# Moving the expert-bias high/low split earlier on ScalarE and GpSimd, with a new wait and a filler between scatters

A Trainium2 kernel in raw Bass, reviewed for correctness before it was run.

## The reference

~~~python
import numpy as np
import jax
import jax.numpy as jnp
def _softmax(x, axis=-1):
    return jax.nn.softmax(x, axis=axis)
def _gelu(x):
    return jax.nn.gelu(x, approximate=True)
def _silu(x):
    return jax.nn.silu(x)
def _sigmoid(x):
    return jax.nn.sigmoid(x)
def _layernorm(x, axis=-1, eps=1e-05):
    m = jnp.mean(x, axis=axis, keepdims=True)
    v = jnp.var(x, axis=axis, keepdims=True)
    return (x - m) / jnp.sqrt(v + eps)
def _scatter_add(tgt, idx, src, axis=0):
    return tgt.at[idx].add(src)
def _segment_sum(src, seg, n):
    return jax.ops.segment_sum(src, seg, n)
kernel_name = 'mk_decoder_postln_d1_seqx_r8_4dee4f'
def setup_inputs(seed: int=0):
    np.random.seed(seed)
    _w = jnp.asarray
    def _rec_inputs():
        import jax
        import jax.numpy as jnp
        _rk = jax.random.key(seed)
        x = -0.0003929 + 0.9999 * jax.random.normal(jax.random.fold_in(_rk, 1), (16, 56, 128), jnp.float32)
        _lenS = 56 - jax.random.randint(jax.random.fold_in(_rk, 7), (16,), 0, max(1, 56 // 4) + 1, jnp.int32)
        _lenS2 = 1500 - jax.random.randint(jax.random.fold_in(_rk, 8), (16,), 0, max(1, 1500 // 4) + 1, jnp.int32)
        _ctx_768P = jax.random.normal(jax.random.fold_in(_rk, 11), (16, 16, 96), jnp.float32)
        _ctx_768c = jax.random.dirichlet(jax.random.fold_in(_rk, 511), 0.3 * jnp.ones((16,), jnp.float32), (16, 1500))
        _ctx_768t = jnp.einsum('bsk,bkd->bsd', _ctx_768c, _ctx_768P)
        _ctx_768t = _ctx_768t * jax.lax.rsqrt(jnp.mean(jnp.square(_ctx_768t)) + 1e-12) * 0.953939
        ctx_768 = -7.36909e-05 + 0.999899 * (_ctx_768t + 0.3 * jax.random.normal(jax.random.fold_in(_rk, 611), (16, 1500, 96), jnp.float32))
        return (x, ctx_768)
    x, ctx_768 = _rec_inputs()
    def _L0_attn_setup():
        import jax, jax.numpy as jnp
        import numpy as np
        B, L, D = (2, 256, 128)
        K, M, A = (32, 4, 4)
        H = D // K
        CK = 4
        TOTAL = 2 * D + K
        def _glorot(k, shape):
            lim = np.sqrt(6.0 / (shape[0] + shape[1]))
            return jax.random.uniform(k, shape, jnp.float32, -lim, lim)
        key = jax.random.key(seed)
        ks = jax.random.split(key, 8)
        grid = np.linspace(-np.pi / 3, np.pi / 3, M, dtype=np.float32)
        theta = np.tile(grid.reshape(1, 1, 1, 1, M), (1, 1, K, H, 1)).astype(np.float32)
        dr = np.geomspace(0.001, 0.1, K - A).astype(np.float32)
        ar = np.geomspace(0.01, 0.1, A).astype(np.float32)
        return {'x': jax.random.normal(ks[0], (B, L, D), jnp.float32), 'in_proj_w': _glorot(ks[1], (D, TOTAL)), 'conv_w': jax.random.normal(ks[2], (CK, 1, TOTAL), jnp.float32) * 0.1, 'conv_b': jnp.zeros((TOTAL,), jnp.float32), 'theta': jnp.asarray(theta), 'decay_slopes': jnp.asarray(np.log(np.exp(dr) - 1.0)), 'anchor_slopes': jnp.asarray(np.log(np.exp(ar) - 1.0)), 'score_scale': jnp.ones((K,), jnp.float32), 'deriv_logits': jnp.asarray([5.0, 0.0, 0.0], jnp.float32), 'norm_scale': jnp.ones((2 * H * M,), jnp.float32), 'W_re': _glorot(ks[3], (H * M, H)), 'W_im': _glorot(ks[4], (H * M, H)), 'out_proj_w': _glorot(ks[5], (D, D))}
    _L0_attn_all = _L0_attn_setup()
    _L0_attn_in = {k: v for k, v in _L0_attn_all.items() if k in ('in_proj_w', 'conv_w', 'conv_b', 'theta', 'decay_slopes', 'anchor_slopes', 'score_scale', 'deriv_logits', 'norm_scale', 'W_re', 'W_im', 'out_proj_w')}
    del _L0_attn_all
    def _L0_xattn_setup():
        import jax, jax.numpy as jnp
        import numpy as np
        IMG_DIM, TXT_DIM, HID = (128, 96, 128)
        B, LQ, LK = (8, 256, 256)
        key = jax.random.key(seed)
        ks = jax.random.split(key, 8)
        s_img = 1.0 / np.sqrt(IMG_DIM)
        s_txt = 1.0 / np.sqrt(TXT_DIM)
        return {'image_features': jax.random.normal(ks[0], (B, LQ, IMG_DIM), jnp.float32), 'text_features': jax.random.normal(ks[1], (B, LK, TXT_DIM), jnp.float32), 'Wq': jax.random.uniform(ks[2], (IMG_DIM, HID), jnp.float32, -s_img, s_img), 'bq': jax.random.uniform(ks[3], (HID,), jnp.float32, -s_img, s_img), 'Wk': jax.random.uniform(ks[4], (TXT_DIM, HID), jnp.float32, -s_txt, s_txt), 'bk': jax.random.uniform(ks[5], (HID,), jnp.float32, -s_txt, s_txt), 'Wv': jax.random.uniform(ks[6], (TXT_DIM, HID), jnp.float32, -s_txt, s_txt), 'bv': jax.random.uniform(ks[7], (HID,), jnp.float32, -s_txt, s_txt)}
    _L0_xattn_all = _L0_xattn_setup()
    _L0_xattn_in = {k: v for k, v in _L0_xattn_all.items() if k in ('Wq', 'bq', 'Wk', 'bk', 'Wv', 'bv')}
    del _L0_xattn_all
    def _L0_ffn_setup():
        import jax, jax.numpy as jnp
        import numpy as np
        B, S, D, F, E = (2, 256, 128, 512, 8)
        LN_EPS = 1e-05
        def _layer_norm(x, gamma, beta):
            mu = jnp.mean(x, axis=-1, keepdims=True)
            var = jnp.mean(jnp.square(x - mu), axis=-1, keepdims=True)
            return (x - mu) * jax.lax.rsqrt(var + LN_EPS) * gamma + beta
        key = jax.random.key(seed)
        ks = jax.random.split(key, 8)
        def xavier(k, shape):
            fan_in, fan_out = (shape[-1], shape[-2])
            a = jnp.sqrt(6.0 / (fan_in + fan_out))
            return jax.random.uniform(k, shape, jnp.float32, -a, a)
        return {'tgt': jax.random.normal(ks[0], (B, S, D), jnp.float32), 'Wr': xavier(ks[1], (E, D)), 'br': jnp.zeros((E,), jnp.float32), 'W1': xavier(ks[2], (E, F, D)), 'b1': jnp.zeros((E, F), jnp.float32), 'W2': xavier(ks[3], (E, D, F)), 'b2': jnp.zeros((E, D), jnp.float32), 'gamma': jnp.ones((D,), jnp.float32), 'beta': jnp.zeros((D,), jnp.float32)}
    _L0_ffn_all = _L0_ffn_setup()
    _L0_ffn_in = {k: v for k, v in _L0_ffn_all.items() if k in ('Wr', 'br', 'W1', 'b1', 'W2', 'b2', 'gamma', 'beta')}
    del _L0_ffn_all
    return {'x': x, 'ctx_768': ctx_768, 'L0_attn_in_proj_w': _L0_attn_in['in_proj_w'], 'L0_attn_conv_w': _L0_attn_in['conv_w'], 'L0_attn_conv_b': _L0_attn_in['conv_b'], 'L0_attn_theta': _L0_attn_in['theta'], 'L0_attn_decay_slopes': _L0_attn_in['decay_slopes'], 'L0_attn_anchor_slopes': _L0_attn_in['anchor_slopes'], 'L0_attn_score_scale': _L0_attn_in['score_scale'], 'L0_attn_deriv_logits': _L0_attn_in['deriv_logits'], 'L0_attn_norm_scale': _L0_attn_in['norm_scale'], 'L0_attn_W_re': _L0_attn_in['W_re'], 'L0_attn_W_im': _L0_attn_in['W_im'], 'L0_attn_out_proj_w': _L0_attn_in['out_proj_w'], 'L0_xattn_Wq': _L0_xattn_in['Wq'], 'L0_xattn_bq': _L0_xattn_in['bq'], 'L0_xattn_Wk': _L0_xattn_in['Wk'], 'L0_xattn_bk': _L0_xattn_in['bk'], 'L0_xattn_Wv': _L0_xattn_in['Wv'], 'L0_xattn_bv': _L0_xattn_in['bv'], 'L0_ffn_Wr': _L0_ffn_in['Wr'], 'L0_ffn_br': _L0_ffn_in['br'], 'L0_ffn_W1': _L0_ffn_in['W1'], 'L0_ffn_b1': _L0_ffn_in['b1'], 'L0_ffn_W2': _L0_ffn_in['W2'], 'L0_ffn_b2': _L0_ffn_in['b2'], 'L0_ffn_gamma': _L0_ffn_in['gamma'], 'L0_ffn_beta': _L0_ffn_in['beta']}
def reference(x, ctx_768, L0_attn_in_proj_w, L0_attn_conv_w, L0_attn_conv_b, L0_attn_theta, L0_attn_decay_slopes, L0_attn_anchor_slopes, L0_attn_score_scale, L0_attn_deriv_logits, L0_attn_norm_scale, L0_attn_W_re, L0_attn_W_im, L0_attn_out_proj_w, L0_xattn_Wq, L0_xattn_bq, L0_xattn_Wk, L0_xattn_bk, L0_xattn_Wv, L0_xattn_bv, L0_ffn_Wr, L0_ffn_br, L0_ffn_W1, L0_ffn_b1, L0_ffn_W2, L0_ffn_b2, L0_ffn_gamma, L0_ffn_beta):
    import jax
    import jax.numpy as jnp
    def _L0_attn_ref(x, in_proj_w, conv_w, conv_b, theta, decay_slopes, anchor_slopes, score_scale, deriv_logits, norm_scale, W_re, W_im, out_proj_w):
        import jax, jax.numpy as jnp
        import numpy as np
        B, L, D = (2, 256, 128)
        K, M, A = (32, 4, 4)
        H = D // K
        CK = 4
        TOTAL = 2 * D + K
        def _glorot(k, shape):
            lim = np.sqrt(6.0 / (shape[0] + shape[1]))
            return jax.random.uniform(k, shape, jnp.float32, -lim, lim)
        b, l, d = x.shape
        z = x @ in_proj_w
        zp = jnp.pad(z, ((0, 0), (CK - 1, 0), (0, 0)))
        z = jax.lax.conv_general_dilated(zp, conv_w, (1,), 'VALID', dimension_numbers=('NWC', 'WIO', 'NWC'), feature_group_count=TOTAL) + conv_b
        x_val = z[..., :D].reshape(b, l, K, H)
        x_gate = jax.nn.silu(z[..., D:2 * D])
        s_raw = z[..., -K:].reshape(b, l, K, 1)
        pos = jnp.arange(l, dtype=jnp.float32)
        d_slopes = jax.nn.softplus(decay_slopes).reshape(1, 1, K - A, 1)
        dist_d = jnp.maximum(jnp.float32(l - 1) - pos, 0.0)[None, :, None, None]
        w_decay = jnp.exp(-d_slopes * dist_d)
        a_slopes = jax.nn.softplus(anchor_slopes).reshape(1, 1, A, 1)
        w_anchor = jnp.exp(-a_slopes * pos[None, :, None, None])
        time_weight = jnp.concatenate([w_decay, w_anchor], axis=2)
        p = jnp.exp(jnp.clip(score_scale[None, None, :, None] * s_raw, -20.0, 20.0))
        x5 = x_val[..., None]
        phi = x5 * theta
        cos_b, sin_b = (jnp.cos(phi), jnp.sin(phi))
        w = jax.nn.softmax(deriv_logits)
        poly = w[0] + w[1] * x5 - w[2] * jnp.square(x5)
        re_m = poly * cos_b
        im_m = poly * sin_b
        p_w = (p * time_weight)[..., None]
        flat = (b, l, K * H * M)
        merged = jnp.concatenate([(p_w * re_m).reshape(flat), (p_w * im_m).reshape(flat), jnp.broadcast_to(p_w, (b, l, K, H, M)).reshape(flat)], axis=-1)
        num_re, num_im, den = jnp.split(jnp.cumsum(merged, axis=1), 3, axis=-1)
        inv_den = 1.0 / jnp.maximum(den, jnp.float32(0.0001))
        re = (num_re * inv_den).reshape(b, l, K, H * M)
        im = (num_im * inv_den).reshape(b, l, K, H * M)
        mean_sq = (jnp.sum(jnp.square(re), -1) + jnp.sum(jnp.square(im), -1)) / (2.0 * H * M)
        rs = jax.lax.rsqrt(mean_sq[..., None] + 1e-05)
        y = re * rs * norm_scale[:H * M] @ W_re + im * rs * norm_scale[H * M:] @ W_im
        y = y.reshape(b, l, D)
        return y * x_gate @ out_proj_w
    def _L0_xattn_ref(image_features, text_features, Wq, bq, Wk, bk, Wv, bv):
        import jax, jax.numpy as jnp
        import numpy as np
        IMG_DIM, TXT_DIM, HID = (128, 96, 128)
        B, LQ, LK = (8, 256, 256)
        query = jnp.einsum('bqi,ih->bqh', image_features, Wq) + bq
        key = jnp.einsum('bkt,th->bkh', text_features, Wk) + bk
        value = jnp.einsum('bkt,th->bkh', text_features, Wv) + bv
        scale = 1.0 / jnp.sqrt(jnp.asarray(HID, query.dtype))
        scores = jnp.einsum('bqh,bkh->bqk', query, key) * scale
        weights = jax.nn.softmax(scores, axis=-1)
        attended = jnp.einsum('bqk,bkh->bqh', weights, value)
        return attended
    def _L0_ffn_ref(tgt, Wr, br, W1, b1, W2, b2, gamma, beta):
        import jax, jax.numpy as jnp
        import numpy as np
        B, S, D, F, E = (2, 256, 128, 512, 8)
        LN_EPS = 1e-05
        def _layer_norm(x, gamma, beta):
            mu = jnp.mean(x, axis=-1, keepdims=True)
            var = jnp.mean(jnp.square(x - mu), axis=-1, keepdims=True)
            return (x - mu) * jax.lax.rsqrt(var + LN_EPS) * gamma + beta
        logits = jnp.einsum('bsd,ed->bse', tgt, Wr) + br
        top_v, top_i = jax.lax.top_k(logits, 2)
        top_w = jax.nn.softmax(top_v, axis=-1)
        n_exp = logits.shape[-1]
        router_w = jnp.sum(jax.nn.one_hot(top_i, n_exp, dtype=top_w.dtype) * top_w[..., None], axis=-2)
        h = jnp.einsum('bsd,efd->bsef', tgt, W1) + b1
        h = jax.nn.relu(h)
        o = jnp.einsum('bsef,edf->bsed', h, W2) + b2
        tgt2 = jnp.einsum('bsed,bse->bsd', o, router_w)
        return _layer_norm(tgt + tgt2, gamma, beta)
    x = _layernorm(x + _L0_attn_ref(x, L0_attn_in_proj_w, L0_attn_conv_w, L0_attn_conv_b, L0_attn_theta, L0_attn_decay_slopes, L0_attn_anchor_slopes, L0_attn_score_scale, L0_attn_deriv_logits, L0_attn_norm_scale, L0_attn_W_re, L0_attn_W_im, L0_attn_out_proj_w), axis=-1)
    x = _layernorm(x + _L0_xattn_ref(x, ctx_768, L0_xattn_Wq, L0_xattn_bq, L0_xattn_Wk, L0_xattn_bk, L0_xattn_Wv, L0_xattn_bv), axis=-1)
    x = _layernorm(x + _L0_ffn_ref(x, L0_ffn_Wr, L0_ffn_br, L0_ffn_W1, L0_ffn_b1, L0_ffn_W2, L0_ffn_b2, L0_ffn_gamma, L0_ffn_beta), axis=-1)
    return x
_drawn_inputs = setup_inputs
def setup_inputs(seed=0):
    import zlib
    import numpy as np
    out = dict(_drawn_inputs(seed))
    spreads = {'L0_attn_conv_b': (0.0, 0.1),
     'L0_attn_score_scale': (1.0, 0.6),
     'L0_attn_norm_scale': (1.0, 0.2),
     'L0_ffn_br': (0.0, 0.1),
     'L0_ffn_b1': (0.0, 0.1),
     'L0_ffn_b2': (0.0, 0.1),
     'L0_ffn_gamma': (1.0, 0.2),
     'L0_ffn_beta': (0.0, 0.1)}
    factors = {'L0_attn_theta': 3.11,
     'L0_attn_decay_slopes': 64.0,
     'L0_attn_anchor_slopes': 64.0,
     'L0_attn_W_im': 3.052,
     'L0_xattn_bq': 8.0,
     'L0_xattn_bk': 64.0}
    for name, (base, spread) in spreads.items():
        noise = np.random.default_rng([zlib.crc32(name.encode()), seed]).standard_normal(out[name].shape)
        drawn = base * np.exp(spread * noise) if base else spread * noise
        out[name] = jnp.asarray(drawn.astype(out[name].dtype))
    for name, factor in factors.items():
        out[name] = (out[name] * factor).astype(out[name].dtype)
    return out
~~~

## The kernel before

This version failed with a data race:

~~~text
RaceCondition: Serialization hazard (Pool instruction with Q7 core 2 reading SBUF partitions 32-47 then Pool instruction with Q7 core 0 reading SBUF partitions 32-47): the earlier instruction completes at semaphore $210 >= 96 and engine Pool has only waited for $210 >= 0 when the current instruction issues; two Q7 cores both reading, or both writing, the same 16 SBUF partitions at the same time can corrupt data and hang the Pool engine (seen on trn2 hardware). Make the Pool engine wait for the earlier instruction's completion before it issues the current one.
Earlier instruction:
I-3893 :  PL DMACopy out=[dt.float32@slots_set:[[130, 7296], [1, 130]]] in=[dt.float32@mix_set+650:[[2688, 112], [1, 130]], dt.int32@slot_i_set+5:[[14, 112], [1, 1]], R[Pool_last_index_3891]] queue=qPoolDynamic mode=Copy oob_is_err=True cce_op=AluOpType.bypass single_packet=False ant_dge_precooked=False  update:S[rows_scattered]+=16
Current instruction:
I-3896 :  PL TensorTensor wait:S[x2_plus_beta_ready]>=5 out=[dt.float16@b1_hl_set+16384:[[512, 8], [1, 512]]] in=[dt.float32@xpad_set+30208:[[944, 8], [1, 512]], dt.float16@b1_hl_set+16384:[[512, 8], [1, 512]]] op=AluOpType.subtract  update:S[expert_bias_low]++1
~~~

Parts that the change does not touch are left out, as marked.

~~~python
from contextlib import ExitStack
from math import log, pi, sqrt
import numpy as np
import concourse.bass as bass
from concourse import mybir
ALU = mybir.AluOpType
ACT = mybir.ActivationFunctionType
AX = mybir.AxisListType
F32 = mybir.dt.float32
F16 = mybir.dt.float16
I32 = mybir.dt.int32
U32 = mybir.dt.uint32
B, L, D = 16, 56, 128
K, H, M = 32, 4, 4
TAPS = 4
SK, DC = 1500, 96
E, F = 8, 512
T = B * L
HALVES = 2
HB = B // HALVES
HW = HB * L
PAIRS = B // 2
PT = 2 * L
PPH = PAIRS // HALVES
GAP = 64
GT = GAP + L
KP, KC = 125, 12
KR = 128
SN = 500
SB = SK // SN
FC = F // 128
WS = 16.0
SLOTS = 3
XP = PAIRS - 1
TS = 128
REGION = -(-XP * PT // TS)
EXTRA = (2 * XP * PT - 2) // TS
TILES = E + EXTRA
ROWS = (E * REGION + 1) * TS
ROW = D + 2
PATTERN = 14
NOWHERE = 1 << 20
BK = 128
BIAS_ROWS = 40
GROUPS = (range(0, 2), range(2, 4), range(4, 5), range(5, 6), range(6, 7))
OB = 4
XB = 3
RAW = 5
HEAD = 5
POOL_SPLITS = 5
SEQUENCE = [("pair", e) for e in range(HEAD)] + [("tile", t) for t in range(TILES)] + [("pair", e) for e in
                                                                                      range(HEAD, E)]
MAGIC = 1.5 * 2.0 ** 23
TURN = 6.283185
LN_EPS = 1e-5
V_DOWN = 20
FIRST = [("w_in", 3 * D), ("conv_b", 3), ("theta", M), ("slope", 1), ("dist", L), ("score_scale", 1), ("deriv", 3),
         ("norm_scale", 2 * M), ("w_ri", 2 * M * H), ("group_of", K)]
SMALL = [("group_mask", D), ("ident", D), ("w_out", D), ("w_qT", D),
         ("b_q", 1), ("w_k", DC + 1), ("w_v", D), ("w_r", E), ("b_r", E), ("gamma", D), ("beta", D), ("iota", E),
         ("dest", 2 * XP), ("region", E), ("extra", EXTRA)]
HALF = [("before", PT), ("ident", 128), ("ones", TS), ("pick", E * TS)]
# ... lines 63 to 79 left out
def decoder_kernel(nc, x_T, x_tok, ctx, ctx_T, first, conv_w, small, half, ones, bias, w_1, w_2, slots, ret, out):
    with ExitStack() as stack:
        def sb(name, shape, dt=F32):
            return stack.enter_context(nc.sbuf_tensor(name, shape, dt))
        def sem(name):
            return stack.enter_context(nc.semaphore(name))
        bank = stack.enter_context(nc.psum_tensor("bank", [128, 8, 512], F32))
# ... lines 87 to 263 left out
        s_half = sem("half_constants_loaded")
        m_wh, m_wl = sem("expert_weights_high"), sem("expert_weights_split")
        r_log, r_lg, r_top, r_idx = sem("logits_done"), sem("logits_read"), sem("top_two_found"), sem("top_two_indexed")
        r_sel, r_rank, r_rk = sem("choices_ready"), sem("ranks_done"), sem("ranks_read")
# ... lines 268 to 282 left out
        f_y = sem("sums_done")
        m_x2b = sem("x2_plus_beta_ready")
        f_var, f_rstd = sem("first_variance_ready"), sem("first_rstd_ready")
        f_var2, f_rstd2 = sem("last_variance_ready"), sem("last_rstd_ready")
# ... lines 287 to 289 left out
        VALUE, GATE, SCORE = range(3)
        Z_ORDER = [(0, VALUE), (0, SCORE), (1, VALUE), (1, SCORE), (0, GATE), (1, GATE)]
        Z = {cg: n for n, cg in enumerate(Z_ORDER)}
        Y_BANK, SS_BANK, O_BANK = (6, 7), (7, 6), (3, 7)
        X1_PARTS = (range(0, 1), range(1, PPH), range(PPH, PAIRS))
        T_BANK, QK_BANK = (4, 3, 7), (6, 5, 7)
        SUM_BANK, TURN_BANK = 5, 6
# ... lines 297 to 302 left out
        TURNED_BANK = [(3, 4, 6)] + [(3, 4, 3)] * (PAIRS - 2) + [(0, 1, 3)]
        SUM_BANKS = [SUM_BANK] * (PAIRS - 1) + [2]
        C_EPS, C_HALFPI, C_FACTOR, C_ONE, C_ROUTE = range(5)
        @block.sync
        def _(sp_):
# ... lines 308 to 358 left out
            for e in range(RAW, E):
                for which in range(2):
                    sp_.wait_ge(m_wl, 2 * (e - RAW) + which + 1)
                    load_w(which, e, e % RAW)
            sp_.wait_ge(r_scat, 16 * 2 * XP)
# ... lines 364 to 381 left out
        def _(pe):
# ... lines 383 to 599 left out
            def weights_of(n):
                kind, k = SEQUENCE[n]
                if kind == "tile" and k >= E:
                    pe.wait_ge(t_stage, k - E + 1)
                    return stage[:, (k - E) % XB], stage_pick[:, (k - E) % XB]
                pe.wait_ge(m_wl, 2 * k + 2)
                return home16[:, k], pick[:, k]
            def turn_tile(t):
# ... lines 608 to 670 left out
            SUM_AT = (3, 7, 0, 1)
# ... lines 672 to 681 left out
        def _(act):
# ... lines 683 to 742 left out
                own_.need(a)
                nc.scalar.activation(to, tmp, ACT.Exp, scale=-0.5).then_inc(done, 1)
            def mix_inv_std(n):
                w = slice(X1_PARTS[n][0], X1_PARTS[n][-1] + 1)
                act.wait_ge(s_var, n + 1)
                inv_std(own, mv[:, w, 1], lnv[:, w], rstd[:, w], s_rstd)
            def x1T_copy(n):
                act.wait_ge(s_x1t, n + 1)
                a, b = X1_PARTS[n][0] * PT, (X1_PARTS[n][-1] + 1) * PT
                nc.scalar.copy(x1T[:, a:b], bank[:, T_BANK[n], 0:b - a]).then_inc(s_x1T, 1)
            def folded_query_weights():
                act.wait_ge(a_wqk, 1)
                nc.scalar.copy(w_qk[:], bank[:, 7, 0:DC + 1]).then_inc(a_wqksb, 1)
                nc.scalar.activation(qkbias[:], bank[0:DC + 1, 7, 128:129], ACT.Copy, scale=1.0 / sqrt(D)
                                     ).then_inc(a_wqksb, 1)
            def queried_keys(n):
                act.wait_ge(a_qk, n + 1)
                a, b = X1_PARTS[n][0] * PT, (X1_PARTS[n][-1] + 1) * PT
                nc.scalar.activation(qk_all[:, a:b], bank[0:DC + 1, QK_BANK[n], 0:b - a], ACT.Identity,
                                     bias=qkbias[:], scale=1.0 / sqrt(D)).then_inc(a_qksb, 1)
            loop = Own(act, loop_a)
            def weights_exp(i):
                s = i % 2
                act.wait_ge(a_max, i + 1)
                nc.scalar.activation(exp_sb[s].rearrange("q (n k) -> q n k", n=SB), bank[0:GT, 0:SB, 0:SN], ACT.Exp,
                                     bias=neg_max[0:GT, :], accum_out=den[:, s:s + 1]).then_inc(a_exp, 1)
            def turned_copy(i):
                act.wait_ge(a_t, 3 * i + 3)
                nc.scalar.copy(expT_sb[i][:, 8:12, :], bank[0:KP, TURNED_BANK[i][2], 0:4 * GT]
                               .rearrange("p (c q) -> p c q", c=4)).then_inc(a_et2, 1)
            def turned_sum(i):
                act.wait_ge(a_ut, i + 1)
                nc.scalar.copy(uT_sb[:].rearrange("d (j l) -> d j l", j=2),
                               bank[0:DC + 1, TURN_BANK, 256:256 + 2 * GAP]
                               .rearrange("d (j l) -> d j l", j=2)[:, :, 0:L]).then_inc(a_utsb, 1)
            def attended_inv_std(i):
                act.wait_ge(a_res, i + 1)
                s = i % 2
                inv_std(loop, attend_mv[:, s, 1:2], attend_lnv[:, s:s + 1], attend_rstd[:, s:s + 1], a_rstd)
            def route_weights(n):
                w = slice(GROUPS[n][0], GROUPS[n][-1] + 1)
                act.wait_ge(r_diff, n + 1)
                a = own.mark(nc.scalar.activation(tsm[:, 1, w], tsm[:, 0, w], ACT.Exp))
                own.need(a)
                a = own.mark(nc.scalar.activation(tsm[:, 2, w], tsm[:, 1, w], ACT.Ln, bias=cst[0:PT, C_ONE:C_ONE + 1]))
                own.need(a)
                act.wait_ge(r_dest, 1)
                nc.scalar.activation(rows[:, w, 0, D], tsm[:, 2, w], ACT.Exp, scale=-1.0,
                                     bias=cst[0:PT, C_ROUTE:C_ROUTE + 1]).then_inc(r_exp, 1)
            def bias_high():
                act.wait_ge(s_bias, 16)
                act.wait_ge(s_bz, 1)
                a = own.mark(nc.scalar.activation(bias_raw[0:BIAS_ROWS, F:], bias_raw[0:BIAS_ROWS, F:], ACT.Copy,
                                                  scale=WS))
                nc.scalar.activation(b1_hl[0:BIAS_ROWS], bias_raw[0:BIAS_ROWS, 0:F], ACT.Copy)
                own.need(a)
                nc.scalar.activation(b2_hl[0:BIAS_ROWS], bias_raw[0:BIAS_ROWS, F:], ACT.Copy).then_inc(s_bhi, 1)
            def last_weights():
                act.wait_ge(r_diff, PAIRS - 2)
                a = own.mark(nc.scalar.activation(tsm[:, 1, XP:], tsm[:, 0, XP:], ACT.Exp))
                own.need(a)
                a = own.mark(nc.scalar.activation(tsm[:, 2, XP:], tsm[:, 1, XP:], ACT.Ln,
                                                  bias=cst[0:PT, C_ONE:C_ONE + 1]))
                own.need(a)
                nc.scalar.activation(tsm[:, 3, XP:], tsm[:, 2, XP:], ACT.Exp, scale=-1.0,
                                     bias=cst[0:PT, C_ROUTE:C_ROUTE + 1]).then_inc(r_exp, 1)
            def high_rows(i):
                act.wait_ge(r_dest, 1)
                act.wait_ge(a_x2, i + 1)
                nc.scalar.activation(rows16[:, i, :, 0:D], x2[:, i, :].unsqueeze(1).broadcast_to([PT, 2, D]),
                                     ACT.Copy).then_inc(r_hi, 1)
            def split_high(which, e):
                if e == 0:
                    act.wait_ge(s_v, 2)
                act.wait_ge(s_w[RAW * which + e % RAW], 16 * (e // RAW + 1))
                raw = w_raw[:, e % RAW, which, :]
                if e < POOL_SPLITS:
                    a = own.mark(nc.scalar.activation(raw, raw, ACT.Copy, scale=WS))
                    own.need(a)
                nc.scalar.activation(home16[:, e, which, 0, :], raw, ACT.Copy, scale=1.0 if e < POOL_SPLITS else WS
                                     ).then_inc(m_wh, 1)
            def attend_turn(i):
                if i + 1 < PAIRS:
                    weights_exp(i + 1)
                if i == 1:
                    factor(1)
                if i == 2:
                    x1T_copy(2)
                if i:
                    turned_sum(i - 1)
                turned_copy(i)
                if i == 0:
                    square(1, M, M + 2)
                    square(1, M + 2, 2 * M)
                if i == 2:
                    queried_keys(2)
                if i:
                    if i == 1:
                        mix_inv_std(2)
                    attended_inv_std(i - 1)
                if i == 1:
                    split_high(0, 0)
                if i == 2:
                    split_high(1, 0)
                    split_high(0, 1)
                    split_high(1, 1)
                if i == 3:
                    high_rows(0)
                if i >= 3:
                    high_rows(i - 2)
                if 3 <= i < 6:
                    split_high(0, i - 1)
                    split_high(1, i - 1)
                if i in (3, 5):
                    route_weights((3, 5).index(i))
                if i == 6:
                    bias_high()
            read_values(0)
            angles(0)
            read_scores(0)
            exponentials(0)
            act.preload_act_table_set("silu_and_others")
            cosines(0)
            sines(0)
            read_values(1)
            angles(1)
            read_scores(1)
            read_gates(0)
            folded_query_weights()
            cosines(1)
            square(0, 0, M)
            sines(1)
            square(0, M, M + 2)
            square(0, M + 2, 2 * M)
            read_gates(1)
            act.preload_act_table_set("natural_log_exp_and_others")
            exponentials(1)
            factor(0)
            mix_inv_std(0)
            x1T_copy(0)
            queried_keys(0)
            mix_inv_std(1)
            x1T_copy(1)
            weights_exp(0)
            queried_keys(1)
            square(1, 0, M)
            for i in range(PAIRS - 1):
                attend_turn(i)
            route_weights(2)
            high_rows(PAIRS - 3)
            turned_copy(PAIRS - 1)
            turned_sum(PAIRS - 2)
            route_weights(3)
            turned_sum(PAIRS - 1)
            attended_inv_std(PAIRS - 2)
            attended_inv_std(PAIRS - 1)
            high_rows(PAIRS - 2)
            act.wait_ge(a_x2t, PAIRS)
            nc.scalar.copy(x7[:, 0, :], bank[:, TURN_BANK, 384:384 + PT]).then_inc(t_x7h, 1)
            route_weights(4)
            def hidden_high(n):
                kind, k = SEQUENCE[n]
                cols = PT if kind == "pair" else TS
                act.wait_ge(t_h, n + 1)
                if n >= 3:
                    act.wait_ge(t_o, n - 2)
                nc.scalar.activation(hh[:, n % 3, :, 0:cols], bank[:, n % 3, :].rearrange("p (f t) -> p f t", f=FC)
                                     [:, :, 0:cols], ACT.Relu).then_inc(t_hh, 1)
            def turned_tile(t):
                act.wait_ge(t_T, t + 1)
                act.wait_ge(t_h, at_tile(t - 3) + 1)
                nc.scalar.copy(xT[:, t % 3].rearrange("p w t -> p (w t)"), turn16[t % 2][:, 0:2 * TS]).then_inc(t_xa, 1)
            def weighted(n):
                t = SEQUENCE[n][1]
                act.wait_ge(t_o, n + 1)
                if t >= OB:
                    act.wait_ge(t_sc[t % OB], 16 * (t // OB))
                nc.scalar.activation(out_st[:, t % OB, :], bank[:, 4 + n % 3, 0:D], ACT.Copy,
                                     scale=xs[:, t, D:D + 1]).then_inc(t_os, 1)
            hidden_high(0)
            for n in range(len(SEQUENCE)):
                if HEAD <= n + 2 < HEAD + TILES and SEQUENCE[n + 2][1] >= E:
                    turned_tile(SEQUENCE[n + 2][1])
                if n + 1 < len(SEQUENCE):
                    hidden_high(n + 1)
                if n == 0:
                    last_weights()
                if 1 <= n < 7:
                    split_high((n + 1) % 2, POOL_SPLITS + (n - 1) // 2)
                if SEQUENCE[n][0] == "tile":
                    weighted(n)
            def final_inv_std(q, second):
                w = slice(2 * q, 2 * q + 2)
                act.wait_ge(f_var2 if second else f_var, q + 1)
                inv_std(own, mv[:, w, 1], lnv[:, w], rstd2[:, w] if second else rstd[:, w],
                        f_rstd2 if second else f_rstd)
            def final_norm(q):
                act.wait_ge(f_bias, q + 1)
                for j in (2 * q, 2 * q + 1):
                    ins = nc.scalar.activation(x1[:, j, :], acc[:, j, :], ACT.Identity, bias=nmr[:, j:j + 1],
                                               scale=rstd2[:, j:j + 1])
                ins.then_inc(f_out, 1)
            final_inv_std(0, False)
            final_inv_std(1, False)
            final_inv_std(0, True)
            final_inv_std(2, False)
            final_norm(0)
            final_inv_std(1, True)
            final_inv_std(3, False)
            final_norm(1)
            final_inv_std(2, True)
            final_norm(2)
            final_inv_std(3, True)
            final_norm(3)
        @block.vector
        def _(dve):
            own = Own(dve, own_v)
            V = nc.vector
            V.memset(reset[:, 0:HW], 1.0).then_inc(s_warm, 1)
            own.mark(V.memset(reset[:, HW:], 1.0))
            V.memset(u_sb[:, DC:], 1.0)
            V.memset(cst[:, C_EPS:C_EPS + 1], LN_EPS)
            V.memset(cst[:, C_HALFPI:C_HALFPI + 1], pi / 2)
            V.memset(cst[:, C_FACTOR:C_FACTOR + 1], -0.5 * V_DOWN * log(2.0))
            V.memset(cst[:, C_ROUTE:C_ROUTE + 1], -2.0 * log(WS))
            V.memset(ones8[:], 1.0)
            V.memset(cst[:, C_ONE:C_ONE + 1], 1.0).then_inc(s_cst, 1)
            def fold(g):
                dve.wait_ge(s_cw[g], 16)
                V.tensor_tensor(w_conv[:, g], par("w_in")[:, g * D:(g + 1) * D].unsqueeze(1)
                                .broadcast_to([128, TAPS, D]), convw_sb[:, g], ALU.mult).then_inc(s_convw, 1)
            dve.wait_ge(s_in, 16)
            fold(VALUE)
            own.mark(V.scalar_tensor_tensor(sp[:, 0:1], par("slope"), -1.0, par("slope"), ALU.mult, ALU.max))
            a = own.mark(V.tensor_reduce(dsm[:, 3:4], par("deriv"), AX.X, ALU.max))
            own.need(a)
            V.tensor_scalar(dsm[:, 0:3], par("deriv"), dsm[:, 3:4], None, ALU.subtract).then_inc(s_sd, 1)
            own.mark(V.tensor_scalar(theta_t[:], par("theta"), 1.0 / (2 * pi), None, ALU.mult))
            dve.wait_ge(s_sp, 3)
            a = own.mark(V.scalar_tensor_tensor(sp[:, 3:4], par("slope"), 0.0, sp[:, 2:3], ALU.max, ALU.add))
            own.need(a)
            V.tensor_scalar(sp[:, 3:4], sp[:, 3:4], -1.0, None, ALU.mult).then_inc(s_sd, 1)
            V.tensor_tensor(sbias[:], par("conv_b")[:, 2:3], par("score_scale"), ALU.mult).then_inc(s_sd, 1)
            a = own.mark(V.tensor_reduce(dsm[:, 7:8], dsm[:, 4:7], AX.X, ALU.add))
            own.need(a)
            a = own.mark(V.reciprocal(dsm[:, 7:8], dsm[:, 7:8]))
            own.need(a)
            a = own.mark(V.tensor_scalar(dsm[:, 8:11], dsm[:, 4:7], dsm[:, 7:8], None, ALU.mult))
            own.need(a)
            a = own.mark(V.tensor_scalar(dsm[:, 11:12], dsm[:, 10:11], -1.0, None, ALU.mult))
            fold(SCORE)
            fold(GATE)
            own.need(1)
            dve.wait_ge(s_warm, 2)
            own.mark(V.memset(reset[:].rearrange("p (n l) -> p n l", l=L)[:, :, 0:1], 0.0))
            W = M * HW
            def clip(c):
                dve.wait_ge(s_sc, c + 1)
                V.tensor_scalar(sc[:, c, :], sc[:, c, :], 20.0, -20.0, ALU.min, ALU.max).then_inc(s_score, 1)
            def polynomial(c):
                a = own.mark(V.tensor_scalar(poly[c], xv[:, c, :], dsm[:, 11:12], dsm[:, 9:10], ALU.mult, ALU.add))
# ... lines 1004 to 1347 left out
            def split_low(which, e):
                dve.wait_ge(m_wl, 2 * e + which)
                dve.wait_ge(m_wh, 2 * e + which + 1)
                V.scalar_tensor_tensor(home16[:, e, which, 1, :], w_raw[:, e % RAW, which, :], WS,
                                       home16[:, e, which, 0, :], ALU.mult, ALU.subtract).then_inc(m_wl, 1)
            def pair_out(n):
                e = SEQUENCE[n][1]
                dve.wait_ge(t_o, n + 1)
                if e == 0:
                    dve.wait_ge(m_rw7, 1)
                else:
                    dve.wait_ge(t_acc, e)
                V.scalar_tensor_tensor(acc[:, XP, :], bank[0:PT, 4 + n % 3, 0:D], rw7[:, 2, e:e + 1],
                                       acc[:, XP, :] if e else x2[:, XP, :], ALU.mult, ALU.add).then_inc(t_acc, 1)
            hidden_low(0)
            last_route()
            expert = []
            def expert_of_extra(k):
                if k == 0:
                    dve.wait_ge(r_map, 1)
                expert.append(dve.value_load(map_e[0:1, k:k + 1], min_val=0, max_val=E - 1))
            for n in range(len(SEQUENCE)):
                if HEAD - 2 <= n < HEAD + E - 2:
                    turned_tile(n + 2 - HEAD)
                if n + 1 < len(SEQUENCE):
                    hidden_low(n + 1)
                if SEQUENCE[n][0] == "pair":
                    pair_out(n)
                if n == 0:
                    tile_map()
                if 4 <= n < 10:
                    split_low(n % 2, POOL_SPLITS + (n - 4) // 2)
                for k in range(n - 1, n) if 1 <= n <= EXTRA else ():
                    expert_of_extra(k)
                if n == HEAD + E - 3:
                    dve.wait_ge(m_wl, 2 * E)
                if HEAD + E - 3 <= n < HEAD + TILES - 3:
                    staged(n - (HEAD + E - 3))
            def summed_at(j):
                if j == XP:
                    return acc[:, j, :]
                return bank[0:PT, (3, 7, 0, 1)[j // 2], (j % 2) * D:(j % 2 + 1) * D]
            def returned(q):
                dve.wait_ge(f_y, q + 1)
                if q == 3:
                    dve.wait_ge(t_acc, E)
                for j in (2 * q, 2 * q + 1):
                    a = own.mark(V.bn_stats(stat[:, j, :], summed_at(j)))
                own.need(a)
                for j in (2 * q, 2 * q + 1):
                    a = V.bn_aggr(mv[:, j, :], stat[:, j, :])
                a.then_inc(f_var, 1)
            def last_sum(q):
                dve.wait_ge(m_x2b, PAIRS)
                dve.wait_ge(f_var, q + 1)
                for j in (2 * q, 2 * q + 1):
                    a = own.mark(V.scalar_tensor_tensor(acc[:, j, :], summed_at(j), mv[:, j, 0:1], par("gamma", PT),
                                                        ALU.subtract, ALU.mult))
                own.need(a)
                dve.wait_ge(f_rstd, q + 1)
                for j in (2 * q, 2 * q + 1):
                    a = own.mark(V.scalar_tensor_tensor(acc[:, j, :], acc[:, j, :], rstd[:, j:j + 1], x2b[:, j, :],
                                                        ALU.mult, ALU.add))
                own.need(a)
                for j in (2 * q, 2 * q + 1):
                    a = own.mark(V.bn_stats(stat[:, j, :], acc[:, j, :]))
                own.need(a)
                for j in (2 * q, 2 * q + 1):
                    a = V.bn_aggr(mv[:, j, :], stat[:, j, :])
                a.then_inc(f_var2, 1)
            def final_bias(q):
                w = slice(2 * q, 2 * q + 2)
                dve.wait_ge(f_rstd2, q + 1)
                V.scalar_tensor_tensor(nmr[:, w], mv[:, w, 0], -1.0, rstd2[:, w], ALU.mult, ALU.mult).then_inc(f_bias, 1)
            returned(0)
            returned(1)
            last_sum(0)
            returned(2)
            final_bias(0)
            last_sum(1)
            returned(3)
            final_bias(1)
            last_sum(2)
            last_sum(3)
            final_bias(2)
            final_bias(3)
        @block.gpsimd
        def _(pool):
            G = nc.gpsimd
            G.memset(pattern, 0.0).then_inc(s_pat0, 1)
            pool.wait_ge(s_pat0, 1)
            G.memset(pattern[:, :, D + 1:].bitcast(U32), NOWHERE).then_inc(s_pat, 1)
            G.memset(b1_hl[:], 0.0)
            G.memset(b2_hl[:], 0.0).then_inc(s_bz, 1)
            def low_rows(i):
                pool.wait_ge(r_hi, i + 1)
                G.tensor_tensor(rows16[:, i, :, D:2 * D], x2[:, i, :].unsqueeze(1).broadcast_to([PT, 2, D]),
                                rows16[:, i, :, 0:D], ALU.subtract).then_inc(r_row, 1)
            def plus_beta(i):
                pool.wait_ge(a_x2, i + 1)
                G.tensor_tensor(x2b[:, i, :], x2[:, i, :], par("beta", PT), ALU.add).then_inc(m_x2b, 1)
            def split_low(which, e):
                pool.wait_ge(m_wh, 2 * e + which + 1)
                G.tensor_tensor(home16[:, e, which, 1, :], w_raw[:, e % RAW, which, :], home16[:, e, which, 0, :],
                                ALU.subtract).then_inc(m_wl, 1)
            def second_weights(n):
                w = slice(GROUPS[n][0], GROUPS[n][-1] + 1)
                pool.wait_ge(r_exp, n + 1)
                G.tensor_tensor(rows[:, w, 1, D], rows[:, w, 0, D], tsm[:, 1, w], ALU.mult).then_inc(r_wt, 1)
            def scatter(i, w):
                n = [i in g for g in GROUPS].index(True)
                pool.wait_ge(s_init, 16 * (E * REGION // PATTERN + 1))
                pool.wait_ge(r_row, i + 1)
                pool.wait_ge(r_slot, n + 1)
                pool.wait_ge(r_wt, n + 1)
                G.indirect_dma_start(slots[:], bass.IndirectOffsetOnAxis(ap=slot_i[:, i, w:w + 1], axis=0),
                                     rows[:, i, w, :], None).then_inc(r_scat, 16)
            pool.wait_ge(s_sq, 4)
            G.tensor_tensor(sums[:, 0:2 * HW], sums[:, 0:2 * HW], sums[:, 2 * HW:4 * HW], ALU.add).then_inc(s_fold, 1)
            def bias_low():
                low = slice(32, BIAS_ROWS)
                pool.wait_ge(s_bhi, 1)
                pool.wait_ge(m_x2b, PAIRS - 3)
                G.tensor_tensor(b1_hl[low], bias_raw[low, 0:F], b1_hl[low], ALU.subtract).then_inc(s_blo, 1)
                pool.wait_ge(s_blo, 1)
                G.tensor_tensor(b2_hl[low], bias_raw[low, F:], b2_hl[low], ALU.subtract).then_inc(s_blo, 1)
                pool.wait_ge(s_blo, 2)
            def pause():
                G.memset(idle, 0.0).then_inc(s_pause, 1)
            pool.wait_ge(s_o, 2)
            G.tensor_copy(rows_u[:, :, :, D + 1], par("dest", PT).rearrange("p (i w) -> p i w", i=XP)).then_inc(r_dest, 1)
            pool.wait_ge(a_max, 5)
            split_low(0, 0)
            split_low(1, 0)
            split_low(0, 1)
            split_low(1, 1)
            low_rows(0)
            low_rows(1)
            second_weights(0)
            plus_beta(0)
            plus_beta(1)
            split_low(0, 2)
            scatter(0, 0)
            split_low(1, 2)
            scatter(0, 1)
            low_rows(2)
            scatter(1, 0)
            plus_beta(2)
            split_low(0, 3)
            scatter(1, 1)
            split_low(1, 3)
            low_rows(3)
            second_weights(1)
            plus_beta(3)
            split_low(0, 4)
            split_low(1, 4)
            low_rows(4)
            scatter(2, 0)
            plus_beta(4)
            scatter(2, 1)
            bias_low()
            scatter(3, 0)
            low_rows(5)
            scatter(3, 1)
            second_weights(2)
            pause()
            scatter(4, 0)
            pause()
            scatter(4, 1)
            second_weights(3)
            pause()
            scatter(5, 0)
            low_rows(6)
            scatter(5, 1)
            second_weights(4)
            pause()
            scatter(6, 0)
            pause()
            scatter(6, 1)
            for i in range(PAIRS - 3, PAIRS):
                plus_beta(i)
            for t in range(TILES):
                pool.wait_ge(t_os, t + 1)
                G.indirect_dma_start(ret[:], bass.IndirectOffsetOnAxis(ap=xs_u[:, t, D + 1:D + 2], axis=0),
                                     out_st[:, t % OB, :], None, bounds_check=2 * XP * PT - 1, oob_is_err=False
                                     ).then_inc(t_sc[t % OB], 16)
    return nc
def kernel(x, ctx_768, L0_attn_in_proj_w, L0_attn_conv_w, L0_attn_conv_b, L0_attn_theta, L0_attn_decay_slopes,
           L0_attn_anchor_slopes, L0_attn_score_scale, L0_attn_deriv_logits, L0_attn_norm_scale, L0_attn_W_re,
           L0_attn_W_im, L0_attn_out_proj_w, L0_xattn_Wq, L0_xattn_bq, L0_xattn_Wk, L0_xattn_bk, L0_xattn_Wv,
           L0_xattn_bv, L0_ffn_Wr, L0_ffn_br, L0_ffn_W1, L0_ffn_b1, L0_ffn_W2, L0_ffn_b2, L0_ffn_gamma,
           L0_ffn_beta):
    import concourse.bacc as bacc
    from concourse.bass_utils import run_bass_kernel_spmd
    def f32(a):
        return np.asarray(a)
    def rows(a):
        return np.broadcast_to(f32(a).reshape(1, -1), (128, f32(a).size))
    def pad(a):
        a = f32(a)
        return np.concatenate([a, np.zeros((128 - a.shape[0], a.shape[1]), a.dtype)])
    x = f32(x)
    w_in, cw, cb = f32(L0_attn_in_proj_w), f32(L0_attn_conv_w).reshape(TAPS, -1), f32(L0_attn_conv_b).reshape(1, -1)
    w_in, cw, cb = (np.concatenate([a[:, :2 * D], np.repeat(a[:, 2 * D:], H, axis=1)], axis=1) for a in (w_in, cw, cb))
    group = np.arange(128) // H
    pos = np.arange(L)
    dist = np.where((np.arange(128) < H * (K - 4))[:, None], (L - 1 - pos)[None], pos[None]).astype(np.float32)
    w_ri = np.concatenate([f32(L0_attn_W_re).reshape(H, M, H), f32(L0_attn_W_im).reshape(H, M, H)], axis=1)
    ns = f32(L0_attn_norm_scale).reshape(2, H, M).transpose(1, 0, 2).reshape(H, 2 * M)
    small = {
        "w_in": w_in,
        "conv_b": cb.reshape(3, 128).T,
        "theta": f32(L0_attn_theta).reshape(128, M),
        "slope": np.repeat(np.concatenate([f32(L0_attn_decay_slopes), f32(L0_attn_anchor_slopes)]), H)[:, None],
        "dist": dist,
        "score_scale": np.repeat(f32(L0_attn_score_scale), H)[:, None],
        "deriv": rows(L0_attn_deriv_logits),
        "norm_scale": np.tile(ns, (K, 1)),
        "w_ri": np.tile(w_ri.reshape(H, 2 * M * H), (K, 1)),
        "group_of": (group[:, None] == np.arange(K)[None]).astype(np.float32),
        "group_mask": (group[:, None] == group[None]).astype(np.float32),
        "ident": np.eye(128, dtype=np.float32),
        "w_out": f32(L0_attn_out_proj_w),
        "w_qT": f32(L0_xattn_Wq).T,
        "b_q": f32(L0_xattn_bq)[:, None],
        "w_k": np.concatenate([f32(L0_xattn_Wk), f32(L0_xattn_bk)[None]]).T,
        "w_v": pad(np.concatenate([f32(L0_xattn_Wv), f32(L0_xattn_bv)[None]])),
        "w_r": f32(L0_ffn_Wr).T,
        "b_r": rows(L0_ffn_br),
        "gamma": rows(L0_ffn_gamma),
        "beta": rows(L0_ffn_beta),
        "iota": rows(np.arange(E, dtype=np.float32)),
        "dest": (np.arange(128)[:, None] * 2 * XP + np.arange(2 * XP)[None]).astype(np.float32),
        "region": rows(np.arange(E, dtype=np.float32) * (REGION * TS)),
        "extra": rows(np.arange(EXTRA, dtype=np.float32)),
    }
    half = {
        "before": np.triu(np.ones((128, PT)), 1),
        "ident": np.eye(128),
        "ones": np.ones((128, TS)),
        "pick": np.repeat(pad(np.concatenate([np.eye(32, E) * WS, np.eye(E) * WS])), TS, axis=1),
    }
    bias = np.zeros((BIAS_ROWS, F + D), np.float32)
    for at in (0, 32):
        bias[at:at + E] = np.concatenate([f32(L0_ffn_b1), f32(L0_ffn_b2)], axis=1)
    ctx = f32(ctx_768)
    arrays = {
        "x_T": np.pad(x.transpose(2, 0, 1), ((0, 0), (0, 0), (TAPS - 1, 0))),
        "x_tok": x.reshape(PAIRS, PT, D).transpose(1, 0, 2),
        "ctx": np.pad(ctx.reshape(B, KP, KC, DC), ((0, 0), (0, KR - KP), (0, 0), (0, 0))),
        "ctx_T": ctx.reshape(B, KP, KC, DC).transpose(0, 3, 2, 1).reshape(B, DC, SK),
        "first": np.concatenate([small[name] for name, _ in FIRST], axis=1),
        "conv_w": cw.reshape(TAPS, 3, D).transpose(1, 0, 2).reshape(-1),
        "small": np.concatenate([small[name] for name, _ in SMALL], axis=1),
        "half": np.concatenate([half[name] for name, _ in HALF], axis=1).astype(np.float16),
        "ones": np.ones((1, SLOTS * 2 * SK), np.float32),
        "bias": bias,
        "w_1": f32(L0_ffn_W1).transpose(0, 2, 1),
        "w_2": f32(L0_ffn_W2).reshape(E, D, FC, 128).transpose(0, 3, 2, 1).reshape(E, 128, FC * D),
    }
    arrays = {name: np.ascontiguousarray(a) for name, a in arrays.items()}
    nc = bacc.Bacc("TRN2", target_bir_lowering=False, num_devices=1)
    args = [nc.dram_tensor(name, a.shape, mybir.dt.from_np(a.dtype), kind="ExternalInput").ap()
            for name, a in arrays.items()]
    out = nc.dram_tensor("out", (PT, PAIRS, D), F32, kind="ExternalOutput").ap()
    slots = nc.dram_tensor("slots", (ROWS, ROW), F32, kind="Internal").ap()
    ret = nc.dram_tensor("ret", (2 * XP * PT, D), F32, kind="Internal").ap()
    decoder_kernel(nc, *args, slots, ret, out)
    ran = run_bass_kernel_spmd(nc, [arrays], core_ids=[0])
    return ran.results[0]["out"].transpose(1, 0, 2).reshape(B, L, D)
~~~

## The change

The expert biases are kept as fp16 high and low halves: ScalarE writes the high half on rows 0 to 39, and GpSimd subtracts it from the raw bias on rows 32 to 39. This change runs the high half before the attention loop and the low half right after the first four weight splits, ahead of every indirect scatter. The low half now waits on the weight-split semaphore, so the partition-32 instructions start only once the preceding GpSimd work is complete. A small idle memset takes the old place between two scatters.

~~~diff
--- before.py
+++ after.py
@@ -854,10 +854,8 @@
                     split_high(0, i - 1)
                     split_high(1, i - 1)
                 if i in (3, 5):
                     route_weights((3, 5).index(i))
-                if i == 6:
-                    bias_high()
             read_values(0)
             angles(0)
             read_scores(0)
             exponentials(0)
@@ -884,8 +882,9 @@
             mix_inv_std(1)
             x1T_copy(1)
             weights_exp(0)
             queried_keys(1)
+            bias_high()
             square(1, 0, M)
             for i in range(PAIRS - 1):
                 attend_turn(i)
             route_weights(2)
@@ -1466,9 +1465,9 @@
             G.tensor_tensor(sums[:, 0:2 * HW], sums[:, 0:2 * HW], sums[:, 2 * HW:4 * HW], ALU.add).then_inc(s_fold, 1)
             def bias_low():
                 low = slice(32, BIAS_ROWS)
                 pool.wait_ge(s_bhi, 1)
-                pool.wait_ge(m_x2b, PAIRS - 3)
+                pool.wait_ge(m_wl, 4)
                 G.tensor_tensor(b1_hl[low], bias_raw[low, 0:F], b1_hl[low], ALU.subtract).then_inc(s_blo, 1)
                 pool.wait_ge(s_blo, 1)
                 G.tensor_tensor(b2_hl[low], bias_raw[low, F:], b2_hl[low], ALU.subtract).then_inc(s_blo, 1)
                 pool.wait_ge(s_blo, 2)
@@ -1480,8 +1479,9 @@
             split_low(0, 0)
             split_low(1, 0)
             split_low(0, 1)
             split_low(1, 1)
+            bias_low()
             low_rows(0)
             low_rows(1)
             second_weights(0)
             plus_beta(0)
@@ -1504,9 +1504,9 @@
             low_rows(4)
             scatter(2, 0)
             plus_beta(4)
             scatter(2, 1)
-            bias_low()
+            pause()
             scatter(3, 0)
             low_rows(5)
             scatter(3, 1)
             second_weights(2)
~~~

## The check

The check is the build for the chip, then a run in the instruction-level simulator with its race detector on. The run must end, and the outputs must be finite and agree with the reference within bounds. The ways it can end:

A. it passes
B. a data race: two accesses to the same memory (SBUF, PSUM or DRAM) that nothing orders, a PSUM bank conflict among them
C. a semaphore race: a wait that different increments can meet, or an increment or clear that is not ordered with a wait and can change what the wait sees
D. deadlock or hang: instructions wait on each other for ever, whether the build finds the cycle, the simulator stops, or the run times out
E. NaN or inf turns up in an output or on the way
F. wrong values: finite, but they differ from the reference by more than the check allows
G. a read of memory that was never written or still holds another tile's data, or an access out of bounds
H. the build refuses the kernel: no space, an operand or instruction that the hardware rules do not allow, or a check of the builder such as low-precision accumulation
I. the chip stops the program with an error

## The review, before the run

**Q7 overlap before the moved code.** `low = slice(32, BIAS_ROWS)` makes Q7 core 0 work on partitions 32-47, which core 2 serves in an instruction starting at partition 0. The old `m_x2b` wait covered `plus_beta(4)` but not `scatter(2, 1)`, which followed it.

The Pool order is now four `split_low` calls, then `bias_low()`. Each `split_low` ends in `.then_inc(m_wl, 1)`, so `pool.wait_ge(m_wl, 4)` is met only when `split_low(1, 1)` has completed. VectorE also increments `m_wl`, but its first call waits for `2 * e + which` = 10, so it cannot supply any of these four.

No Pool DMA precedes `bias_low`, since the first `scatter(0, 0)` comes later. The earlier `rows_u` copy has no direct Pool wait on `r_dest`. The Trainium skill's GPSIMD Engine Reference has each core start an instruction only after finishing its share of the previous one, so completion of the 128-partition `split_low(1, 1)` covers it.

**Q7 overlap after it.** The two subtractions are separated by `wait_ge(s_blo, 1)`. The block ends with `wait_ge(s_blo, 2)`, so core 0 has left partitions 32-47 before `low_rows(0)` uses core 2. Safe.

**Data order for the bias tiles.**
- The Pool memsets of `b1_hl` and `b2_hl` end in `s_bz`. `bias_high` waits for `s_bz` and `s_bias`.
- The in-place scale of `bias_raw[:, F:]` is guarded by `own.need(a)` before it is read.
- `s_bhi` sits on the last of three in-order ScalarE instructions, and `bias_low` waits for it.
- `own.mark` counts follow emission order, so moving the call renumbers them consistently.

**Deadlock on Pool and ScalarE.** `bias_low` needs `m_wl` 4, which needs `split_high(1, 1)` in turn 2. ScalarE issues `bias_high` before turn 0, so `s_bhi` is not a late wait. `bias_high` needs only `s_bz`, set at the start of Pool, and `s_bias`.

**Deadlock through the sync queue.** This place deserves the least trust. The error text shows `bias_raw` living in `xpad_set` (row 944 = 16 × 59), so its load must follow the convolution matmuls. ScalarE has passed `read_gates(1)` by then, so the data dependence is satisfiable.

The issuing queue's code is not shown. If the bias load stood behind a context-slot wait that needs `turned_copy(0)`, ScalarE would wait on `s_bias` for ever. With `SLOTS = 3`, the first three pairs should need no such wait. A load placed before the later refills is the natural layout.

**Lost orderings.** The old `m_x2b` wait and the late `s_bhi` wait could have ordered something by accident. The visible consumers carry their own waits: `scatter` on `r_row`, `r_slot` and `r_wt`; `low_rows` on `r_hi`; `second_weights` on `r_exp`; `last_sum` on `m_x2b` 8.

**Filler.** The extra `pause()` rewrites `idle` and raises `s_pause` to six in total instead of five. No shown code waits on `s_pause`. Repeated writes to `idle` have no wait between them, and the former failure came before any pause was reached. The same cores write the same partitions in order, which looks tolerable. It remains a smaller doubt, as does `idle`'s start partition.

**Build and hardware rules.** The instructions in the move are the same ones that already built. ScalarE uses `ACT.Copy`, which appears in every table set, so moving it forces no wrong table.

**Values.** The arithmetic is unchanged. Rows 32-39 are loaded by the host, and `pick` sums the high and low rows. No new uninitialised read appears.

Chances: A 70%, B 10%, C 2%, D 11%, E 1%, F 3%, G 1%, H 1%, I 1%.

Forecast: A

## The result

The version failed with a data race.

~~~text
RaceCondition: Single-core race (core 0)
WRITE(xpad) without proper synchronization with prior op WRITE(xpad) which is Pool instruction #42, but this WRITE is only synchronized with Pool instructions through #34.
Prior Instruction I-3900 :  PL Memset out=[dt.float32@xpad_set+640:[[944, 128], [1, 300]]] mode=Const constant=0  update:S[pause_over]++1
Current Instruction I-3919 :  PL Memset out=[dt.float32@xpad_set+640:[[944, 128], [1, 300]]] mode=Const constant=0  update:S[pause_over]++1
~~~

## The repair

A later version passed the same check. Against the failing version:

~~~diff
--- before.py
+++ after.py
@@ -1465,19 +1465,21 @@
             G.tensor_tensor(sums[:, 0:2 * HW], sums[:, 0:2 * HW], sums[:, 2 * HW:4 * HW], ALU.add).then_inc(s_fold, 1)
             def bias_low():
                 low = slice(32, BIAS_ROWS)
                 pool.wait_ge(s_bhi, 1)
                 pool.wait_ge(m_wl, 4)
                 G.tensor_tensor(b1_hl[low], bias_raw[low, 0:F], b1_hl[low], ALU.subtract).then_inc(s_blo, 1)
                 pool.wait_ge(s_blo, 1)
                 G.tensor_tensor(b2_hl[low], bias_raw[low, F:], b2_hl[low], ALU.subtract).then_inc(s_blo, 1)
                 pool.wait_ge(s_blo, 2)
-            def pause():
+            def pause(k):
+                if k:
+                    pool.wait_ge(s_pause, k)
                 G.memset(idle, 0.0).then_inc(s_pause, 1)
             pool.wait_ge(s_o, 2)
             G.tensor_copy(rows_u[:, :, :, D + 1], par("dest", PT).rearrange("p (i w) -> p i w", i=XP)).then_inc(r_dest, 1)
             pool.wait_ge(a_max, 5)
             split_low(0, 0)
             split_low(1, 0)
             split_low(0, 1)
             split_low(1, 1)
             bias_low()
@@ -1499,36 +1501,36 @@
             low_rows(3)
             second_weights(1)
             plus_beta(3)
             split_low(0, 4)
             split_low(1, 4)
             low_rows(4)
             scatter(2, 0)
             plus_beta(4)
             scatter(2, 1)
-            pause()
+            pause(0)
             scatter(3, 0)
             low_rows(5)
             scatter(3, 1)
             second_weights(2)
-            pause()
+            pause(1)
             scatter(4, 0)
-            pause()
+            pause(2)
             scatter(4, 1)
             second_weights(3)
-            pause()
+            pause(3)
             scatter(5, 0)
             low_rows(6)
             scatter(5, 1)
             second_weights(4)
-            pause()
+            pause(4)
             scatter(6, 0)
-            pause()
+            pause(5)
             scatter(6, 1)
             for i in range(PAIRS - 3, PAIRS):
                 plus_beta(i)
             for t in range(TILES):
                 pool.wait_ge(t_os, t + 1)
                 G.indirect_dma_start(ret[:], bass.IndirectOffsetOnAxis(ap=xs_u[:, t, D + 1:D + 2], axis=0),
                                      out_st[:, t % OB, :], None, bounds_check=2 * XP * PT - 1, oob_is_err=False
                                      ).then_inc(t_sc[t % OB], 16)
     return nc
~~~

## Why

**The fault.** The helper is

`def pause():`
`G.memset(idle, 0.0).then_inc(s_pause, 1)`

Every call writes the same bytes, and nothing shown waits on `s_pause`. Two calls are ordered only if some other Pool wait between them covers the first. The message names one buffer for both writes, `xpad_set+640`, 128 partitions by 300 columns, and both raise `pause_over`.

**Which two calls.** The old `bias_low` held four waits and two subtractions. In the earlier message its first subtraction is I-3896, three after `scatter(2, 1)` at I-3893, which fits one number per wait. Moving these six ahead of the scatters shifts `scatter(2, 1)` to I-3899. So I-3900 is the new `pause()` that took the old place of `bias_low()`.

The next call follows `second_weights(2)`. That fits I-3919 if each scatter takes seven numbers: 7 + 2 + 7 + 2 and the memset make 19.

**Why "through #34".** Between the two calls stand `scatter(3, 0)`, `low_rows(5)`, `scatter(3, 1)` and `second_weights(2)`. Pair 3 is in `GROUPS[1]`, so the scatters wait for `r_wt` 2, meaning `second_weights(1)` is complete, and for `r_row` 4, meaning `low_rows(3)`. By the message's #34, the other waits, some of whose producers are not shown, lead to nothing later on Pool.

From `second_weights(1)` the Pool order is:
1. `plus_beta(3)`
2. `split_low(0, 4)`
3. `split_low(1, 4)`
4. `low_rows(4)`
5. `scatter(2, 0)`
6. `plus_beta(4)`
7. `scatter(2, 1)`
8. the new `pause()`

That is eight steps, and 42 − 34 = 8. The second memset therefore issues with Pool known complete only through `second_weights(1)`, while the first memset may still be open.

**What the change did.** The added call makes this particular pair. The helper's flaw is older: the previous version already had five unordered calls, but it stopped at `bias_low` before reaching any. On the shown waits, every later adjacent pair is open too, because each `pause` comes after the `second_weights` and `low_rows` that the next scatters wait for. Removing only the new call would therefore have left the next pair exposed (not run).

**The repair.** `pool.wait_ge(s_pause, k)` under `if k:` does the work. When call k issues, exactly k memsets precede it, each adding 1, so the wait is met only when all of them are complete. `pause(0)` has no predecessor and needs no wait. The arguments 0 to 5 match the six calls in order. This is a real ordering of the writes, not a way of hiding them from the detector.

Nothing else in the repair changes behaviour. `bias_low`, its `m_wl` wait and its new position are identical in the failing and passing versions, so they played no part in this race. That the later version passed also shows the moved `bias_high` and `bias_low` neither deadlock nor bring back the Q7 hazard.

**Not settled.** The detector's absolute numbering is not explained; only the difference is checked here. Only the first pair was reported; the others are read from the code.

## On a chip

Probably only the checker objects. Both memsets write 0.0 to the same 128 partitions, the Trainium skill's GPSIMD Engine Reference gives each Q7 core the same 16 partitions in both and lets it start the next instruction only after its share of the last, and no shown line reads `idle`. No chip run is shown.

## The review in hindsight

The review found the exact place and kept it only as a smaller doubt: "Repeated writes to `idle` have no wait between them, and the former failure came before any pause was reached. The same cores write the same partitions in order, which looks tolerable."

What was assumed without checking is that the check tolerates same-engine overlapping writes when the cores keep order. The argument was about the hardware, whereas the check asks for a wait that orders the two accesses.

The same Pool block argues against that assumption. The first two memsets overlap on `pattern`, and the code puts `pool.wait_ge(s_pat0, 1)` between them. `pause()` has no such line, and the review itself noted that no shown code waits on `s_pause`.

Its remark that the earlier run stopped before any `pause` was correct but was given too little weight. It meant that run had not tested the calls, so their presence in the old code was no evidence for them. Tracing `r_wt` and `r_row` from the first call to the second would have shown that neither reaches as far as the first memset.

The work on `bias_low`, with the `m_wl` count of 4 and the `s_bhi` path, was sound, and the later pass bears it out. The sync-queue deadlock, named as the least trusted place, did not occur.

## What to carry to other kernels

When a compute helper off TensorE that writes a fixed scratch buffer gains another call, check that a wait or an explicit drain orders each call after the one before, even on one engine and even if the written value never changes. A completion semaphore that is incremented but never waited on orders nothing. When a run stopped early, it did not test the code after that point: review it as new, including lines the change does not touch.
